# Start-up of the attention kernel: the ninth (softmax-sum) columns of the value operand are filled by the scalar engine, with the set-up semaphore counts and the scalar queue's first load rearranged

A Trainium2 kernel in raw Bass, reviewed for correctness before it was run.

## The reference

~~~python
import numpy as np
import jax
import jax.numpy as jnp
def _softmax(x, axis=-1):
    return jax.nn.softmax(x, axis=axis)
def _gelu(x):
    return jax.nn.gelu(x, approximate=True)
def _silu(x):
    return jax.nn.silu(x)
def _sigmoid(x):
    return jax.nn.sigmoid(x)
def _layernorm(x, axis=-1, eps=1e-05):
    m = jnp.mean(x, axis=axis, keepdims=True)
    v = jnp.var(x, axis=axis, keepdims=True)
    return (x - m) / jnp.sqrt(v + eps)
def _scatter_add(tgt, idx, src, axis=0):
    return tgt.at[idx].add(src)
def _segment_sum(src, seg, n):
    return jax.ops.segment_sum(src, seg, n)
kernel_name = 'mk_xattn_ffn_d2_seqx_r8_916309'
def setup_inputs(seed: int=0):
    np.random.seed(seed)
    _w = jnp.asarray
    def _rec_inputs():
        import jax
        import jax.numpy as jnp
        _rk = jax.random.key(seed)
        x = -0.0002928 + 1 * jax.random.normal(jax.random.fold_in(_rk, 1), (32, 64, 128), jnp.float32)
        _lenS = 64 - jax.random.randint(jax.random.fold_in(_rk, 7), (32,), 0, max(1, 64 // 4) + 1, jnp.int32)
        _lenS2 = 64 - jax.random.randint(jax.random.fold_in(_rk, 8), (32,), 0, max(1, 64 // 4) + 1, jnp.int32)
        _ctx_1024P = jax.random.normal(jax.random.fold_in(_rk, 11), (32, 16, 128), jnp.float32)
        _ctx_1024c = jax.random.dirichlet(jax.random.fold_in(_rk, 511), 0.3 * jnp.ones((16,), jnp.float32), (32, 64))
        _ctx_1024t = jnp.einsum('bsk,bkd->bsd', _ctx_1024c, _ctx_1024P)
        _ctx_1024t = _ctx_1024t * jax.lax.rsqrt(jnp.mean(jnp.square(_ctx_1024t)) + 1e-12) * 0.953939
        ctx_1024 = -1.39393e-06 + 0.999914 * (_ctx_1024t + 0.3 * jax.random.normal(jax.random.fold_in(_rk, 611), (32, 64, 128), jnp.float32))
        return (x, ctx_1024)
    x, ctx_1024 = _rec_inputs()
    def _L0_xattn_setup():
        import jax, jax.numpy as jnp
        import numpy as np
        EMBED_DIM = 128
        NUM_HEADS = 16
        HEAD_DIM = EMBED_DIM // NUM_HEADS
        WINDOW = 128
        key = jax.random.key(seed)
        ks = jax.random.split(key, 11)
        B, S, E = (2, 256, EMBED_DIM)
        scale = 1.0 / np.sqrt(E)
        inp = {'q': jax.random.normal(ks[0], (B, S, E), jnp.float32), 'k': jax.random.normal(ks[1], (B, S, E), jnp.float32), 'v': jax.random.normal(ks[2], (B, S, E), jnp.float32), 'Wq': jax.random.normal(ks[3], (E, E), jnp.float32) * scale, 'bq': jnp.zeros((E,), jnp.float32), 'Wk': jax.random.normal(ks[4], (E, E), jnp.float32) * scale, 'bk': jnp.zeros((E,), jnp.float32), 'Wv': jax.random.normal(ks[5], (E, E), jnp.float32) * scale, 'bv': jnp.zeros((E,), jnp.float32), 'Wo': jax.random.normal(ks[6], (E, E), jnp.float32) * scale, 'bo': jnp.zeros((E,), jnp.float32)}
        return inp
    _L0_xattn_all = _L0_xattn_setup()
    _L0_xattn_in = {k: v for k, v in _L0_xattn_all.items() if k in ('Wq', 'bq', 'Wk', 'bk', 'Wv', 'bv', 'Wo', 'bo')}
    del _L0_xattn_all
    def _L0_ffn_setup():
        import jax, jax.numpy as jnp
        import numpy as np
        B, S, D, M, E, K = (2, 256, 128, 176, 8, 2)
        key = jax.random.key(seed)
        k0, k1, k2, k3, k4 = jax.random.split(key, 5)
        scale = 0.02
        return {'x': jax.random.normal(k0, (B, S, D), dtype=jnp.float32), 'w_gate': jax.random.normal(k1, (D, E), dtype=jnp.float32) * scale, 'w_g': jax.random.normal(k2, (E, D, M), dtype=jnp.float32) * scale, 'w_u': jax.random.normal(k3, (E, D, M), dtype=jnp.float32) * scale, 'w_d': jax.random.normal(k4, (E, M, D), dtype=jnp.float32) * scale}
    _L0_ffn_all = _L0_ffn_setup()
    _L0_ffn_in = {k: v for k, v in _L0_ffn_all.items() if k in ('w_gate', 'w_g', 'w_u', 'w_d')}
    del _L0_ffn_all
    def _L1_xattn_setup():
        import jax, jax.numpy as jnp
        import numpy as np
        DIM = 128
        NUM_HEADS = 16
        HEAD_DIM = DIM // NUM_HEADS
        key = jax.random.key(seed)
        ks = jax.random.split(key, 11)
        B, N, C = (2, 256, DIM)
        s = 1.0 / np.sqrt(C)
        inp = {'q': jax.random.normal(ks[0], (B, N, C), jnp.float32), 'k': jax.random.normal(ks[1], (B, N, C), jnp.float32), 'v': jax.random.normal(ks[2], (B, N, C), jnp.float32), 'Wq': jax.random.normal(ks[3], (C, C), jnp.float32) * s, 'bq': jnp.zeros((C,), jnp.float32), 'Wk': jax.random.normal(ks[4], (C, C), jnp.float32) * s, 'bk': jnp.zeros((C,), jnp.float32), 'Wv': jax.random.normal(ks[5], (C, C), jnp.float32) * s, 'bv': jnp.zeros((C,), jnp.float32), 'Wo': jax.random.normal(ks[6], (C, C), jnp.float32) * s, 'bo': jnp.zeros((C,), jnp.float32)}
        return inp
    _L1_xattn_all = _L1_xattn_setup()
    _L1_xattn_in = {k: v for k, v in _L1_xattn_all.items() if k in ('Wq', 'bq', 'Wk', 'bk', 'Wv', 'bv', 'Wo', 'bo')}
    del _L1_xattn_all
    def _L1_ffn_setup():
        import jax, jax.numpy as jnp
        import numpy as np
        D_MODEL, D_FF, N_EXPERTS, TOP_K = (128, 512, 8, 2)
        key = jax.random.key(seed)
        k0, k1, k2, k3 = jax.random.split(key, 4)
        x = jax.random.normal(k0, (2, 256, D_MODEL), dtype=jnp.float32)
        gate_w = jax.random.normal(k1, (D_MODEL, N_EXPERTS), dtype=jnp.float32) * 0.02
        W1 = jax.random.normal(k2, (N_EXPERTS, D_MODEL, D_FF), dtype=jnp.float32) * 0.02
        b1 = jnp.zeros((N_EXPERTS, D_FF), dtype=jnp.float32)
        W2 = jax.random.normal(k3, (N_EXPERTS, D_FF, D_MODEL), dtype=jnp.float32) * 0.02
        b2 = jnp.zeros((N_EXPERTS, D_MODEL), dtype=jnp.float32)
        return {'x': x, 'gate_w': gate_w, 'W1': W1, 'b1': b1, 'W2': W2, 'b2': b2}
    _L1_ffn_all = _L1_ffn_setup()
    _L1_ffn_in = {k: v for k, v in _L1_ffn_all.items() if k in ('gate_w', 'W1', 'b1', 'W2', 'b2')}
    del _L1_ffn_all
    return {'x': x, 'ctx_1024': ctx_1024, 'L0_xattn_Wq': _L0_xattn_in['Wq'], 'L0_xattn_bq': _L0_xattn_in['bq'], 'L0_xattn_Wk': _L0_xattn_in['Wk'], 'L0_xattn_bk': _L0_xattn_in['bk'], 'L0_xattn_Wv': _L0_xattn_in['Wv'], 'L0_xattn_bv': _L0_xattn_in['bv'], 'L0_xattn_Wo': _L0_xattn_in['Wo'], 'L0_xattn_bo': _L0_xattn_in['bo'], 'L0_ffn_w_gate': _L0_ffn_in['w_gate'], 'L0_ffn_w_g': _L0_ffn_in['w_g'], 'L0_ffn_w_u': _L0_ffn_in['w_u'], 'L0_ffn_w_d': _L0_ffn_in['w_d'], 'L1_xattn_Wq': _L1_xattn_in['Wq'], 'L1_xattn_bq': _L1_xattn_in['bq'], 'L1_xattn_Wk': _L1_xattn_in['Wk'], 'L1_xattn_bk': _L1_xattn_in['bk'], 'L1_xattn_Wv': _L1_xattn_in['Wv'], 'L1_xattn_bv': _L1_xattn_in['bv'], 'L1_xattn_Wo': _L1_xattn_in['Wo'], 'L1_xattn_bo': _L1_xattn_in['bo'], 'L1_ffn_gate_w': _L1_ffn_in['gate_w'], 'L1_ffn_W1': _L1_ffn_in['W1'], 'L1_ffn_b1': _L1_ffn_in['b1'], 'L1_ffn_W2': _L1_ffn_in['W2'], 'L1_ffn_b2': _L1_ffn_in['b2']}
def reference(x, ctx_1024, L0_xattn_Wq, L0_xattn_bq, L0_xattn_Wk, L0_xattn_bk, L0_xattn_Wv, L0_xattn_bv, L0_xattn_Wo, L0_xattn_bo, L0_ffn_w_gate, L0_ffn_w_g, L0_ffn_w_u, L0_ffn_w_d, L1_xattn_Wq, L1_xattn_bq, L1_xattn_Wk, L1_xattn_bk, L1_xattn_Wv, L1_xattn_bv, L1_xattn_Wo, L1_xattn_bo, L1_ffn_gate_w, L1_ffn_W1, L1_ffn_b1, L1_ffn_W2, L1_ffn_b2):
    import jax
    import jax.numpy as jnp
    def _L0_xattn_ref(q, k, v, Wq, bq, Wk, bk, Wv, bv, Wo, bo):
        import jax, jax.numpy as jnp
        import numpy as np
        EMBED_DIM = 128
        NUM_HEADS = 16
        HEAD_DIM = EMBED_DIM // NUM_HEADS
        WINDOW = 128
        B, S, E = q.shape
        H, D = (NUM_HEADS, HEAD_DIM)
        Q = (q @ Wq.T + bq).reshape(B, S, H, D).transpose(0, 2, 1, 3)
        K = (k @ Wk.T + bk).reshape(B, S, H, D).transpose(0, 2, 1, 3)
        V = (v @ Wv.T + bv).reshape(B, S, H, D).transpose(0, 2, 1, 3)
        scores = jnp.einsum('bhqd,bhkd->bhqk', Q, K) / jnp.sqrt(jnp.float32(D))
        idx = jnp.arange(S)
        band = jnp.abs(idx[:, None] - idx[None, :]) <= WINDOW
        scores = jnp.where(band[None, None], scores, -jnp.inf)
        probs = jax.nn.softmax(scores, axis=-1)
        out = jnp.einsum('bhqk,bhkd->bhqd', probs, V)
        out = out.transpose(0, 2, 1, 3).reshape(B, S, E)
        return out @ Wo.T + bo
    def _L0_ffn_ref(x, w_gate, w_g, w_u, w_d):
        import jax, jax.numpy as jnp
        import numpy as np
        B, S, D, M, E, K = (2, 256, 128, 176, 8, 2)
        scores = x @ w_gate
        topk_scores, topk_idx = jax.lax.top_k(scores, K)
        topk_probs = jax.nn.softmax(topk_scores, axis=-1)
        gating = jnp.sum(jax.nn.one_hot(topk_idx, E, dtype=topk_probs.dtype) * topk_probs[..., None], axis=-2)
        hidden = jax.nn.silu(jnp.einsum('bsd,edm->ebsm', x, w_g)) * jnp.einsum('bsd,edm->ebsm', x, w_u)
        expert_out = jnp.einsum('ebsm,emd->ebsd', hidden, w_d)
        y = jnp.einsum('bse,ebsd->bsd', gating, expert_out)
        return y
    def _L1_xattn_ref(q, k, v, Wq, bq, Wk, bk, Wv, bv, Wo, bo):
        import jax, jax.numpy as jnp
        import numpy as np
        DIM = 128
        NUM_HEADS = 16
        HEAD_DIM = DIM // NUM_HEADS
        B, Nq, C = q.shape
        Nkv = k.shape[1]
        H, D = (NUM_HEADS, HEAD_DIM)
        qh = (q @ Wq.T + bq).reshape(B, Nq, H, D).transpose(0, 2, 1, 3)
        kh = (k @ Wk.T + bk).reshape(B, Nkv, H, D).transpose(0, 2, 1, 3)
        vh = (v @ Wv.T + bv).reshape(B, Nkv, H, D).transpose(0, 2, 1, 3)
        scale = D ** (-0.5)
        attn = jax.nn.softmax(jnp.einsum('bhqd,bhkd->bhqk', qh, kh) * scale, axis=-1)
        out = jnp.einsum('bhqk,bhkd->bhqd', attn, vh)
        out = out.transpose(0, 2, 1, 3).reshape(B, Nq, C)
        return out @ Wo.T + bo
    def _L1_ffn_ref(x, gate_w, W1, b1, W2, b2):
        import jax, jax.numpy as jnp
        import numpy as np
        D_MODEL, D_FF, N_EXPERTS, TOP_K = (128, 512, 8, 2)
        orig_shape = x.shape
        xf = x.reshape(-1, D_MODEL)
        n_tokens = xf.shape[0]
        router_logits = xf @ gate_w
        topk_vals, topk_idx = jax.lax.top_k(router_logits, TOP_K)
        topk_w = jax.nn.softmax(topk_vals, axis=-1)
        comb = jnp.zeros((n_tokens, N_EXPERTS), dtype=x.dtype)
        comb = comb.at[jnp.arange(n_tokens)[:, None], topk_idx].add(topk_w)
        h = jax.nn.gelu(jnp.einsum('nd,edf->enf', xf, W1) + b1[:, None, :], approximate=False)
        y = jnp.einsum('enf,efd->end', h, W2) + b2[:, None, :]
        out = jnp.einsum('ne,end->nd', comb, y)
        return out.reshape(orig_shape)
    x = x + _L0_xattn_ref(_layernorm(x, axis=-1), ctx_1024, ctx_1024, L0_xattn_Wq, L0_xattn_bq, L0_xattn_Wk, L0_xattn_bk, L0_xattn_Wv, L0_xattn_bv, L0_xattn_Wo, L0_xattn_bo)
    x = x + _L0_ffn_ref(_layernorm(x, axis=-1), L0_ffn_w_gate, L0_ffn_w_g, L0_ffn_w_u, L0_ffn_w_d)
    x = x + _L1_xattn_ref(_layernorm(x, axis=-1), ctx_1024, ctx_1024, L1_xattn_Wq, L1_xattn_bq, L1_xattn_Wk, L1_xattn_bk, L1_xattn_Wv, L1_xattn_bv, L1_xattn_Wo, L1_xattn_bo)
    x = x + _L1_ffn_ref(_layernorm(x, axis=-1), L1_ffn_gate_w, L1_ffn_W1, L1_ffn_b1, L1_ffn_W2, L1_ffn_b2)
    return x
_drawn_inputs = setup_inputs
def setup_inputs(seed=0):
    import zlib
    import numpy as np
    out = dict(_drawn_inputs(seed))
    spreads = {'L0_xattn_bq': (0.0, 0.404),
     'L0_xattn_bk': (0.0, 2.0),
     'L0_xattn_bv': (0.0, 0.1),
     'L0_xattn_bo': (0.0, 0.1),
     'L1_xattn_bq': (0.0, 1.211),
     'L1_xattn_bk': (0.0, 2.0),
     'L1_xattn_bv': (0.0, 0.372),
     'L1_xattn_bo': (0.0, 0.303),
     'L1_ffn_b1': (0.0, 0.696),
     'L1_ffn_b2': (0.0, 0.424)}
    factors = {'L0_ffn_w_gate': 8.0,
     'L0_ffn_w_g': 8.0,
     'L0_ffn_w_u': 8.0,
     'L0_ffn_w_d': 8.0,
     'L1_ffn_W1': 4.701}
    for name, (base, spread) in spreads.items():
        noise = np.random.default_rng([zlib.crc32(name.encode()), seed]).standard_normal(out[name].shape)
        drawn = base * np.exp(spread * noise) if base else spread * noise
        out[name] = jnp.asarray(drawn.astype(out[name].dtype))
    for name, factor in factors.items():
        out[name] = (out[name] * factor).astype(out[name].dtype)
    return out
~~~

## The kernel before

This version passed the check below.

Parts that the change does not touch are left out, as marked.

~~~python
import itertools
from contextlib import ExitStack
import numpy as np
import concourse.bass as bass
from concourse import mybir
F32 = mybir.dt.float32
F16 = mybir.dt.float16
BF16 = mybir.dt.bfloat16
U32 = mybir.dt.uint32
ALU = mybir.AluOpType
ACT = mybir.ActivationFunctionType
AX = mybir.AxisListType
P = 128
SEQ = 64
PER_TILE = P // SEQ
D = 128
HEADS = 16
HD = D // HEADS
PAIRS = HEADS // 2
QUADS = 4
QUAD = HEADS // QUADS
HALF = HEADS * SEQ // 2
VW = HD + 1
WV_PAD = 2 * (P + HD)
EXPERTS = 8
# ... lines 26 to 33 left out
G = 4
EPS = 1e-5
WSCALE = 1024.0
ASCALE = 16.0
ROW = D + 4
SLOTS = 2048
ST = 256
EARLY = 12
MT0 = 5
MT1 = 18
MT = MT0 + MT1
LOADS = 4
OUTS = 8
FILLS = 16
SORT_PARTS = ((0, 4), (4, 8), (8, 10), (10, EARLY), (EARLY, 16))
SUB_FROM = 8
LAST = 14
STORED = {8: 2, 9: 4, 10: 6, 11: 9, 12: 11, 13: 14, 14: 16, 15: 18, 16: 20}
AHEAD = {12: 1}
TABLE = 192
HI_ROW, LO_ROW = 0, 32
# ... lines 55 to 57 left out
def build(nc, a, out):
    tokens = a["x"].shape[0] * a["x"].shape[1]
    TILES = tokens // P
    GROUPS = TILES // G
    GT = G * P
    with ExitStack() as ctx:
        def sb(name, shape, dt):
            return ctx.enter_context(nc.sbuf_tensor(name, shape, dt))
        def sems(names, suffix=""):
            return {n: ctx.enter_context(nc.semaphore(n + suffix)) for n in names.split()}
        x = sb("x_res", [P, TILES, D], F32)
        mv = sb("mean_var", [P, TILES, 2], F32)
        rstd = sb("rstd", [P, TILES], F32)
        mv_now = sb("mv_now", [P, 2 * G, 2], F32)
        act_warm = sb("act_warm", [P, 2], F32)
        zero_eps = sb("zero_eps", [P, 2], F32)
        b1_now = sb("b1_now", [P, STEPS1, MT], F32)
        minus_half = sb("minus_half", [P, 1], F32)
        stats = sb("stats", [P, 2 * G, 6], F32)
        wait_carrier = sb("wait_carrier", [P, 2], F32)
        ident = sb("ident", [P, P], F32)
        ident16 = sb("ident16", [P, P], F16)
        iota8 = sb("iota8", [P, EXPERTS], F32)
        expert_rows = sb("expert_rows", [P, HID0], F16)
        two_rows = sb("two_rows", [P, P], F16)
        w_raw = sb("w_raw", [P, 8, P], F32)
        minus_ident16 = w_raw[:, 0, 0:P // 2].bitcast(F16)
        wT = sb("wT", [P, 2, 8, P], F16)
        wv_flat = [w_raw[:, 4 * l:4 * l + 4, :].rearrange("p n d -> p (n d)")[:, 64:64 + 2 * WV_PAD // 2].bitcast(F16) for l in range(2)]
        col_raw = sb("col_raw", [P, P], F32)
        cols = sb("cols", [P, P], F32)
        N_B1 = EXPERTS * STEPS1
        bias16 = sb("bias16", [P, 6], F32)
        bv_cols = sb("bv_cols", [P, 2, 2, 64], F16)
        bias_sum = sb("bias_sum", [33, 2, P], F32)
        bias_raw = sb("bias_raw", [33, 2, P], F32)
# ... lines 94 to 201 left out
        own, to_now = (carve([2, 2], F32) for n in range(2))
        assert used[0] <= comb_end
        used[0] = comb_end
        xT_now = fx[:, 0, 0:2 * P].rearrange("p (n k) -> p n k", n=2)
        xs_T = fx[:, 1, :].bitcast(F16).rearrange("p (m i k) -> p m i k", m=2, i=2)
        hid1 = area[:, 2048:6144].bitcast(F16).rearrange("p (n i k) -> p n i k", n=8, i=2)
        ys = [part[:, n, :, :] for part in (area[:, 6144:7168].rearrange("p (n h d) -> p n h d", n=4, h=2),
                                            fx[:, 2:4, :].rearrange("p g (m h d) -> p (g m) h d", m=2, h=2)) for n in range(4)]
        ps = ctx.enter_context(nc.psum_tensor("ps", [P, 8, 512], F32))
        half_bank = [ps[:, b, :].bitcast(F16) for b in range(8)]
        m_bank = ps[:, 7, 2 * P:2 * P + P // 2].bitcast(BF16)
        PARTS = ((0, 4), (4, 8), (8, 12), (12, 15), (15, 16))
        part_bank = (0, 1, 2, 3, 5)
        POOL_ROWS = 15
        s = sems("ld_x0 ld_x1 ld_x2 ld_x3 ld_c0 ld_c1 ld_c2 ld_c3 ld_w0 ld_w1 ld_k ld_s col_ps cols ids ones wt_ps wt_hi wt_lo ct_ps ct_hi ct_lo ng "
                 "small_hi small_lo zero st agg ag rs out_d ch0_in ch_in0 ch_in1 ch_hi ch_lo init bv bo_ps bo b2")
        KV = sems("k_ps k_hi k_lo v_ps v_hi v_lo kd0 kd1 xh xt_ps xt q_ps q_hi q_lo", "_kv")
        A = sems("s_half s_ps mx mh ml mt_ps mt fold ex p_ps p_hi p_sub p_f p_lo p_lop o_ps rd on ot_ps ot y_ps res", "_a")
        F = [sems("xh xt_ps xt_hi lg_ps lg top idx ex pr up act hi lo down "
                  + ("gu xd xt_lo oh cb c16 ct_ps ct_a ct_d res t1 gt", "sa a16 rk_ps rk bs place tbl b1_ps b1 slots_ps xs_hi xs_lo gate y "
                     "tok nm wq sc ld0 ld1 ld2 ld3 so0 so1 so2 so3 so4 so5 so6 so7 sum0 sum1 sum2 sum3 add")[l], f"_f{l}") for l in range(2)]
        LD = [F[1][f"ld{n}"] for n in range(LOADS)]
        SO = [F[1][f"so{n}"] for n in range(OUTS)]
        SUM = [F[1][f"sum{n}"] for n in range(GROUPS)]
        sorted_rows = nc.dram_tensor("sorted_rows", (EXPERTS * SLOTS + ST, ROW), U32).ap()
        expert_sums = nc.dram_tensor("expert_sums", (2 * SLOTS + MT * ST, D), F32).ap()
        w_in = [a["L0_ffn_w_g"].rearrange("e d m -> d e m"), a["L0_ffn_w_u"].rearrange("e d m -> d e m"),
                a["L0_ffn_w_d"].rearrange("e m d -> (e m) d").rearrange("(j p) d -> p j d", p=P)]
        w_out = [wg, wu, wd]
        chunks = [a["L1_ffn_W1"][e:e + 2].rearrange("e d f -> d e f") for e in range(0, EXPERTS, 2)]
        chunks += [a["L1_ffn_W2"][e:e + 2].rearrange("e (j p) d -> p (e j) d", p=P) for e in range(0, EXPERTS, 2)]
        CHUNK_STEPS = (2, 7, 12, 17)
        VALUES_AT = ((0,), (1,), (2, 3), (4, 5))
        PIECE_STEPS = tuple(range(1, 13))
        PIECES = len(PIECE_STEPS)
# ... lines 237 to 239 left out
        W_NAMES = [f"L{l}_xattn_W{n}" for l in range(2) for n in "qkvo"]
# ... lines 241 to 264 left out
        def _(sp):
# ... lines 266 to 273 left out
            for g in range(1, GROUPS):
                sp.dma_start(x[:, G * g:G * (g + 1), :], x_dram[:, G * g:G * (g + 1), :]).then_inc((s["ld_x0"], s["ld_x1"], s["ld_x2"], s["ld_x3"])[g], 16)
            def place_keys(l, part):
                n0, n1 = ((0, 1), (1, GROUPS))[part]
# ... lines 278 to 280 left out
                    sp.wait_ge(A["s_ps"], TILES)
                for n in range(QUADS):
                    for j in range(QUAD):
                        rows = slice(32 * n + HD * j, 32 * n + HD * j + HD)
                        sp.dma_start(keys[rows, :, j, r], k_T[rows, :, r]).then_inc((KV["kd0"], KV["kd1"])[part], 16)
            sp.wait_ge(s["ones"], 1)
            sp.dma_start(two_rows[:, :], a["two_rows"]).then_inc(s["ld_s"], 16)
            for n, name in enumerate(["L0_xattn_bo", "L1_xattn_bo"]):
                for r in (0, 32):
                    sp.dma_start(bias_raw[r:r + 1, n, :], a[name].rearrange("(o p) -> o p", o=1)).then_inc(s["ld_s"], 16)
            sp.dma_start(gate_raw[:, 0, :], a["L0_ffn_w_gate"]).then_inc(s["ld_s"], 16)
            sp.dma_start(gate_raw[:, 1, :], a["L1_ffn_gate_w"]).then_inc(s["ld_s"], 16)
            sp.dma_start(ones_raw, a["minus_ones"]).then_inc(s["ld_s"], 16)
            load_weights(1)
            sp.wait_ge(s["zero"], 2)
            sp.wait_ge(s["ones"], 5)
            place_keys(0, 0)
            for c in range(3):
                sp.dma_start(w_stage0[c].rearrange("p (a b) -> p a b", b=w_in[c].shape[2]), w_in[c]).then_inc(s["ch0_in"], 16)
            for dst, name in ((iota8, "iota8"), (expert_rows, "expert_rows"), (table, "table"), (before16, "before16"), (filler_rows, "filler")):
                sp.dma_start(dst[:, :], a[name]).then_inc(s["init"], 16)
            def load_chunk(c):
                sp.dma_start(w_stage[:, c % 2, :].rearrange("p (a b) -> p a b", b=chunks[c].shape[2]),
                             chunks[c]).then_inc((s["ch_in0"], s["ch_in1"])[c % 2], 16)
            load_chunk(0)
            load_chunk(1)
            place_keys(0, 1)
            sp.wait_ge(s["init"], 16 * 5)
            for n in range(FILLS):
                r = slice(EXPERTS * SLOTS // FILLS * n, EXPERTS * SLOTS // FILLS * (n + 1))
                sp.dma_start(sorted_rows[r, :].rearrange("(p m r) w -> p m (r w)", p=P, m=2), filler).then_inc(s["init"], 16)
            sp.dma_start(sorted_rows[EXPERTS * SLOTS:EXPERTS * SLOTS + ST, :].rearrange("(p r) w -> p (r w)", p=P),
                         filler_rows[:, 0:2 * ROW].bitcast(U32)).then_inc(s["init"], 16)
            sp.wait_ge(A["s_ps"], TILES)
            for r in (0, 32):
                sp.dma_start(b2_raw[r:r + 1, :, :], a["L1_ffn_b2"].rearrange("(o e) d -> o e d", o=1)).then_inc(s["b2"], 16)
            for c in range(2, len(chunks)):
                sp.wait_ge(s["ch_lo"], PIECES + 2 * (c - 1))
                load_chunk(c)
            place_keys(1, 0)
            place_keys(1, 1)
            sp.wait_ge(s["ch_lo"], PIECES + 2 * len(chunks))
            sp.dma_start(b1_rows, a["L1_ffn_b1"]).then_inc(s["b2"], 16)
            q = F[1]
            sp.wait_ge(q["tbl"], 2)
# ... lines 326 to 335 left out
                row = rows[j]
                sp.dma_start(slots32[:, j % LOADS, :, :].bitcast(U32), sorted_rows[bass.ds(row, ST), :].rearrange("(p h) w -> p h w", h=2)).then_inc(LD[j % LOADS], 16)
            for n in range(OUTS):
                sp.wait_ge(SO[n], 32 * len(range(n, MT, OUTS)))
            for g in range(GROUPS):
                sp.dma_start(sums[:, 0, G * g:G * (g + 1), :],
                             expert_sums[0:SLOTS, :].rearrange("(p t) d -> p t d", p=P)[:, G * g:G * (g + 1), :]).then_inc(SUM[g], 16)
            for g in range(GROUPS):
                for h in range(2):
                    t0 = G * g + 2 * h
                    sp.wait_ge(q["add"], (G + 2) * g + G + h + 1)
                    sp.dma_start(out_dram[:, t0:t0 + 2, :], x[:, t0:t0 + 2, :]).then_inc(s["out_d"], 16)
            sp.wait_ge(s["out_d"], 16 * 2 * GROUPS)
        @block.scalar
        def _(act):
            act.dma_start(x[:, 0:G, :], x_dram[:, 0:G, :]).then_inc(s["ld_x0"], 16)
            act.wait_ge(s["ones"], 1)
            for n, name in enumerate(["L0_xattn_bq", "L0_xattn_bk", "L0_xattn_bv", "L1_xattn_bq", "L1_xattn_bk", "L1_xattn_bv"]):
                act.dma_start(col_raw[N_B1 + n:N_B1 + n + 1, :], a[name].rearrange("(o p) -> o p", o=1)).then_inc(s["ld_k"], 16)
            def weights_high(l):
                act.wait_ge(s["wt_ps"], l + 1)
                nc.scalar.activation(wq32[:, l, :], ps[:, 6, 0:P], ACT.Copy, scale=ASCALE).then_inc(s["wt_hi"], 1)
                nc.scalar.activation(wo32[:, l, :], ps[:, 6, 3 * P:4 * P], ACT.Copy, scale=ASCALE).then_inc(s["wt_hi"], 1)
                nc.scalar.activation(wT[:, 0, 4 * l + 1:4 * l + 4, :], ps[:, 6, P:4 * P].rearrange("p (a b) -> p a b", a=3),
                                     ACT.Copy, scale=ASCALE).then_inc(s["wt_hi"], 1)
                act.wait_ge(s["wt_hi"], 4 * l + 3)
                act.wait_ge(s["zero"], 7 + l)
                own, turned = value_weights(l, 0)
                nc.scalar.activation(own, turned, ACT.Copy).then_inc(s["wt_hi"], 1)
            def keys_high(l, g):
                n = GROUPS * l + g
                act.wait_ge(KV["k_ps"], n + 1)
                nc.scalar.activation(k_T[:, 0, g * GT:(g + 1) * GT], ps[:, 2 + g % 2, :], ACT.Identity,
                                     bias=bias16[:, 3 * l + 1:3 * l + 2]).then_inc(KV["k_hi"], 1)
            def values_high(l, j):
                act.wait_ge(KV["v_ps"], 2 * GROUPS * l + j + 1)
                hi, lo, f = value_parts(j)
                nc.scalar.activation(hi, f, ACT.Copy).then_inc(KV["v_hi"], 1)
            def turned_queries(l, g):
                n = GROUPS * l + g
                act.wait_ge(KV["xt_ps"], n + 1)
                positive_wait(act, KV["q_ps"], n - 1)
                nc.scalar.activation(xT32[:, g % 2, :], ps[:, 6, :], ACT.Copy).then_inc(KV["xt"], 1)
            def queries_high(l, g):
                n = GROUPS * l + g
# ... lines 381 to 383 left out
            def split_high(n):
                c, r = n // 4, slice(n % 4 * HID0 // 4, (n % 4 + 1) * HID0 // 4)
                act.wait_ge(s["ch0_in"], 16 * 3)
                nc.scalar.activation(w_out[c][:, 0, r], w_stage0[c][:, r], ACT.Copy, scale=WSCALE).then_inc(s["ch_hi"], 1)
            def attention(l):
                q = A
                def step(t):
                    T = TILES * l + t
# ... lines 392 to 394 left out
                    if alive(t + 1):
                        act.wait_ge(q["p_ps"], 2 * T + 3)
                        positive_wait(act, q["o_ps"], T)
                        nc.scalar.activation(pT[:, (t + 1) % 2, 0, 0:4, :], ps[:, 4, :].rearrange("p (a b) -> p a b", a=4),
                                             ACT.Copy).then_inc(q["p_hi"], 1)
                    if alive(t + 2):
                        act.wait_ge(q["mt_ps"], T + 3)
                        positive_wait(act, q["fold"], 2 * T + 2)
                        nc.scalar.activation(m_T[:, t % 2, :], m_bank, ACT.Copy).then_inc(q["mt"], 1)
                    if alive(t + 1):
                        act.wait_ge(q["p_ps"], 2 * T + 4)
                        nc.scalar.activation(pT[:, (t + 1) % 2, 0, 4:8, :], ps[:, 5, :].rearrange("p (a b) -> p a b", a=4),
                                             ACT.Copy).then_inc(q["p_hi"], 1)
                    if alive(t - 1):
                        act.wait_ge(q["ot_ps"], T)
                        positive_wait(act, q["y_ps"], T - 2)
                        nc.scalar.activation(oT[:, (t - 1) % 2, :], ps[:, y_bank(l, t - 1), 0:P], ACT.Copy).then_inc(q["ot"], 1)
                    if l == 1 and alive(t - 3):
                        turned_rows(t - 3)
                    if alive(t + 2):
                        for h in range(2):
                            act.wait_ge(q["fold"], 2 * T + 5 + h)
                            positive_wait(act, q["p_ps"], 2 * T + 1 + h)
                            nc.scalar.activation(probs[:, t % 2, h * HALF:(h + 1) * HALF], ps[:, 2 * (t % 2) + h, :], ACT.Exp,
                                                 scale=float(HD) ** -0.5 / ASCALE ** 2).then_inc(q["ex"], 1)
                    if alive(t + 1) and turned_by_pe(l, t + 1):
                        act.wait_ge(q["p_sub"], t + 2 - SUB_FROM)
                        nc.scalar.activation(pT[:, (t + 1) % 2, 1, 4:8, :], ps[:, 5, :].rearrange("p (a b) -> p a b", a=4),
                                             ACT.Copy).then_inc(q["p_f"], 1)
                    elif alive(t + 1):
                        positive_wait(act, q["p_lop"], T)
                        nc.scalar.activation(p_f[:, (t + 1) % 2, :], ps[:, 5, :], ACT.Copy).then_inc(q["p_f"], 1)
                    if l == 1 and alive(t - 2):
                        rows_normalise(t - 2)
# ... lines 429 to 440 left out
            def turned_rows(j):
                q = F[1]
                act.wait_ge(q["xt_ps"], j + 1)
                positive_wait(act, q["lg_ps"], j - 1)
                nc.scalar.activation(xT_now[:, j % 2, :], ps[:, 6, 3 * P:4 * P], ACT.Copy).then_inc(q["xt_hi"], 1)
            def routing_high(q, p):
                t0, t1 = PARTS[p]
                act.wait_ge(q["xt_ps"], p + 1)
                nc.scalar.activation(xTa[:, 0, t0 * P:t1 * P], ps[:, part_bank[p], 0:(t1 - t0) * P], ACT.Copy).then_inc(q["xt_hi"], 1)
            def sort_rows():
                q = F[1]
# ... lines 452 to 459 left out
            def output_bias_rows():
                act.wait_ge(s["b2"], 32)
                nc.scalar.activation(b2_rows[0:1, :, :], b2_raw[0:1, :, :], ACT.Copy, scale=WSCALE)
                nc.scalar.activation(b2_hi[32:33, :, :], b2_raw[32:33, :, :], ACT.Copy, scale=WSCALE).then_inc(s["b2"], 1)
                act.wait_ge(s["b2"], 33)
                nc.scalar.activation(b2_raw[32:33, :, :], b2_raw[32:33, :, :], ACT.Copy, scale=WSCALE).then_inc(s["b2"], 1)
            def routing(l):
                q = F[l]
# ... lines 468 to 580 left out
        def _(pool):
# ... lines 582 to 590 left out
            def rstds(t, width, n, slot=0):
# ... lines 592 to 594 left out
                nc.gpsimd.tensor_scalar(mv[:, bass.ds(t, width), 0:1], mv_now[:, slot:slot + width, 0:1], -1.0, 0.0, ALU.mult, ALU.add).then_inc(s["ng"], width)
                pool.wait_ge(s["ag"], n + width)
                nc.gpsimd.tensor_tensor(rstd[:, bass.ds(t, width)], mv[:, bass.ds(t, width), 1:2].rearrange("p a o -> p (a o)"),
                                        minus_half[:, 0:1].broadcast_to([P, width]), ALU.pow).then_inc(s["rs"], width)
            def row_normalise(l, t):
                pool.wait_ge(s["rs"], 2 * l * TILES + G * (t // G + 1))
                pool.wait_ge(s["ng"], 2 * l * TILES + G * (t // G + 1))
                nc.gpsimd.tensor_scalar(fx[:, row_slot(l, t // G), (t % G) * P:(t % G + 1) * P], x[:, t, :], mv[:, t, 0:1], rstd[:, t:t + 1],
# ... lines 603 to 607 left out
            def attention(l):
                q = A
                def step(t):
                    T = TILES * l + t
                    if l == 1 and alive(t - 2):
                        j = t - 2
                        pool.wait_ge(s["ag"], j + 3 * TILES + 1)
                        nc.gpsimd.tensor_tensor(rstd[:, j:j + 1], mv[:, j, 1:2], minus_half[:, 0:1], ALU.pow).then_inc(s["rs"], 1)
                    if l == 0 and alive(t - 2):
                        j = t - 2
                        rstds(j, 1, j + TILES, j % 2)
                        if j < POOL_ROWS:
                            pool.wait_ge(s["rs"], j + (2 * l + 1) * TILES + 1)
                            pool.wait_ge(s["ng"], j + (2 * l + 1) * TILES + 1)
                            nc.gpsimd.tensor_scalar(rows_now[j // G][:, j % G * P:(j % G + 1) * P], x[:, j, :], mv[:, j, 0:1], rstd[:, j:j + 1],
# ... lines 623 to 656 left out
            def output_bias_rows():
                pool.wait_ge(s["rs"], 2 * TILES)
                pool.wait_ge(s["b2"], 34)
                nc.gpsimd.tensor_tensor(b2_rows[32:33, :, :], b2_raw[32:33, :, :], b2_hi[32:33, :, :], ALU.subtract).then_inc(s["b2"], 1)
                pool.wait_ge(s["b2"], 35)
            clear_value_weights(0)
            pool.wait_ge(s["zero"], 7)
            pool.wait_ge(s["ones"], 2)
            for g in range(GROUPS):
                rstds(G * g, G, G * g, g % 2 * G)
# ... lines 667 to 681 left out
            for t in range(TILES - G, TILES):
                row_normalise(1, t)
            pool.wait_ge(s["init"], 16 * (5 + FILLS + 1))
            nc.gpsimd.tensor_copy(rows32[:, :, D + 2], token_id).then_inc(F[1]["tok"], 1)
            attention(1)
# ... lines 687 to 691 left out
                pool.wait_ge(q["y"], j + 1)
                for h in range(2):
                    nc.gpsimd.indirect_dma_start(out=expert_sums, out_offset=bass.IndirectOffsetOnAxis(ap=to_row[:, j, h:h + 1], axis=0),
                                                 in_=ys[j % OUTS][:, h, :], in_offset=None).then_inc(SO[j % OUTS], 16)
        @block.vector
        def _(dve):
            def spread(t, slot):
                nc.vector.bn_stats(stats[:, slot, :], x[:, t, :]).then_inc(s["st"], 1)
            def mean_var(slot):
                nc.vector.bn_aggr(mv_now[:, slot, :], stats[:, slot, :]).then_inc(s["agg"], 1)
            nc.vector.memset(col_raw[:, :], 0.0).then_inc(s["ones"], 1)
            nc.vector.memset(zero_eps[:, 0:1], 0.0)
            nc.vector.memset(wait_carrier[:, :], 0.0).then_inc(s["ones"], 1)
            nc.vector.memset(zero_eps[:, 1:2], EPS).then_inc(s["ones"], 1)
            nc.vector.memset(bias_rows[:, :, :], 0.0).then_inc(s["ones"], 1)
            dve.wait_ge(s["ones"], 4)
            nc.vector.memset(m_cols[:, 0, :], 0.0)
            nc.vector.memset(m_cols[:, 1, :], 0.0)
            nc.vector.memset(keys[:, 0, :, :].rearrange("p j k -> p (j k)").bitcast(F32), 0.0).then_inc(s["ones"], 1)
            def weights_low(l):
                dve.wait_ge(s["wt_hi"], 4 * l + 3)
                nc.vector.scalar_tensor_tensor(wT[:, 1, 4 * l + 1:4 * l + 4, :].rearrange("p a b -> p (a b)"), ps[:, 6, P:4 * P], ASCALE,
                                               wT[:, 0, 4 * l + 1:4 * l + 4, :].rearrange("p a b -> p (a b)"),
                                               ALU.mult, ALU.subtract).then_inc(s["wt_lo"], 1)
                dve.wait_ge(s["zero"], 7 + l)
                own, high = value_weights(l, 1)[0], value_weights(l, 0)[1]
                for h in range(2):
                    f = ps[:, 6, 2 * P:3 * P].rearrange("p (a h v) -> p h a v", h=2, v=HD)[:, h]
                    op = nc.vector.scalar_tensor_tensor(own[:, h], f, ASCALE, high[:, h], ALU.mult, ALU.subtract)
                op.then_inc(s["wt_lo"], 1)
            def value_bias_columns():
                for l in range(2):
                    nc.vector.tensor_copy(bv_cols[:, l, 0, 0:64:32], bias16[:, 3 * l + 2:3 * l + 3].broadcast_to([P, 2])).then_inc(s["bv"], 1)
                dve.wait_ge(s["bv"], 2)
                for l in range(2):
                    nc.vector.tensor_tensor(bv_cols[:, l, 1, 0:64:32], bias16[:, 3 * l + 2:3 * l + 3].broadcast_to([P, 2]), bv_cols[:, l, 0, 0:64:32],
                                            ALU.subtract).then_inc(s["bv"], 1)
            def output_bias():
                dve.wait_ge(s["bo_ps"], 1)
                for r in (0, 32):
                    nc.vector.scalar_tensor_tensor(bias_sum[r:r + 1, :, :], bias_raw[r:r + 1, :, :], ASCALE ** 2,
                                                   ps[r:r + 1, 6, 0:2 * P].rearrange("p (l d) -> p l d", l=2), ALU.mult, ALU.add).then_inc(s["bo"], 1)
                dve.wait_ge(s["bo"], 2)
                nc.vector.tensor_copy(bias_rows[0:1, :, :], bias_sum[0:1, :, :]).then_inc(s["bo"], 1)
                nc.vector.tensor_copy(bias_hi[32:33, :, :], bias_sum[32:33, :, :]).then_inc(s["bo"], 1)
                dve.wait_ge(s["bo"], 4)
                nc.vector.tensor_tensor(bias_rows[32:33, :, :], bias_sum[32:33, :, :], bias_hi[32:33, :, :], ALU.subtract).then_inc(s["bo"], 1)
            def group_statistics(g):
                dve.wait_ge((s["ld_x0"], s["ld_x1"], s["ld_x2"], s["ld_x3"])[g], 16)
                positive_wait(dve, s["agg"], G * (g - 1))
                for t in range(G):
                    spread(G * g + t, g % 2 * G + t)
                dve.wait_ge(s["st"], G * g + G)
                positive_wait(dve, s["ng"], G * (g - 1))
                for t in range(G):
                    mean_var(g % 2 * G + t)
            def empty_columns():
                nc.vector.memset(vals[:, :, :, :, :, :, HD:VW].rearrange("p i t b a h o -> p (i t b a h) o"), 0.0).then_inc(s["ones"], 1)
            def ones_columns():
                dve.wait_ge(s["ones"], 6)
                for h2 in range(2):
                    r = slice(64 * h2, 64 * h2 + 64)
                    nc.vector.memset(vals[r, 0, :, :, :, h2, HD:VW].rearrange("p t b a o -> p (t b a) o"), 1.0).then_inc(s["ones"], 1)
            def identities():
                dve.wait_ge(s["ids"], 16)
                nc.vector.tensor_copy(ident16[:, :], ident[:, :])
                nc.vector.tensor_copy(identb[:, :], ident[:, :]).then_inc(s["ones"], 1)
            def small_operands():
                nc.vector.tensor_scalar(gate_w[:, 0, 0, :], gate_raw[:, 0, :], WSCALE, None, ALU.mult).then_inc(s["small_hi"], 1)
                dve.wait_ge(s["small_hi"], 1)
                nc.vector.scalar_tensor_tensor(gate_w[:, 0, 1, :], gate_raw[:, 0, :], WSCALE, gate_w[:, 0, 0, :],
                                               ALU.mult, ALU.subtract).then_inc(s["small_lo"], 1)
            def keys_low(l, g):
                dve.wait_ge(KV["k_hi"], GROUPS * l + g + 1)
                r = slice(g * GT, (g + 1) * GT)
                nc.vector.scalar_tensor_tensor(k_T[:, 1, r], ps[:, 2 + g % 2, :], bias16[:, 3 * l + 1:3 * l + 2], k_T[:, 0, r],
                                               ALU.add, ALU.subtract).then_inc(KV["k_lo"], 1)
            def values_low(l, j):
# ... lines 770 to 777 left out
            def attention(l):
# ... lines 779 to 781 left out
                def statistics(t):
                    dve.wait_ge(q["res"], TILES * l + t + 1)
                    positive_wait(dve, s["agg"], t + ((2 * l + 1) * TILES - 1))
                    spread(t, t % 2)
                    dve.wait_ge(s["st"], t + (2 * l + 1) * TILES + 1)
                    positive_wait(dve, s["ng"], min(t + ((2 * l + 1) * TILES - 1), 3 * TILES))
                    if l == 1:
                        positive_wait(dve, s["ag"], t + (3 * TILES - 1))
                    if l == 1:
                        positive_wait(dve, F[1]["nm"], t - 1)
                    mean_var(t % 2)
                    if l == 1:
                        dve.wait_ge(s["agg"], t + 3 * TILES + 1)
                        nc.vector.tensor_scalar(mv[:, t, 1:2], mv_now[:, t % 2, 1:2], EPS, None, ALU.add).then_inc(s["ag"], 1)
                def row_shift(t):
                    dve.wait_ge(s["rs"], t + 3 * TILES + 1)
                    nc.vector.scalar_tensor_tensor(shift[:, t:t + 1], mv_now[:, t % 2, 0:1], -1.0, rstd[:, t:t + 1],
                                                   ALU.mult, ALU.mult).then_inc(F[1]["nm"], 1)
                def outputs(t):
                    T, u = TILES * l + t + 1, t % 2
                    dve.wait_ge(q["o_ps"], T)
                    o = ps[:, out_bank(l, t), 0:PAIRS * PER_TILE * 2 * VW].rearrange("p (a b h v) -> p a b h v", b=2, h=2, v=VW)
                    nc.vector.reciprocal(rden[:, u, :].rearrange("p (a h) -> p a h", h=2), o[:, :, 0, :, HD]).then_inc(q["rd"], 1)
                    dve.wait_ge(q["rd"], T)
                    positive_wait(dve, q["ot_ps"], T - 2)
# ... lines 807 to 812 left out
                def first_low(t):
                    T = TILES * l + t
# ... lines 815 to 821 left out
                def step(t):
                    T = TILES * l + t
# ... lines 824 to 1067 left out
            def normalise(l, t):
                dve.wait_ge(s["rs"], t + (1 + (2 * l + 1) * TILES))
                dve.wait_ge(s["ng"], t + (1 + (2 * l + 1) * TILES))
                nc.vector.tensor_scalar(rows_now[t // G][:, t % G * P:(t % G + 1) * P], x[:, t, :], mv[:, t, 0:1], rstd[:, t:t + 1],
# ... lines 1072 to 1088 left out
            def experts0():
                q = F[0]
                nc.vector.memset(wait_carrier[:, :], 0.0).then_inc(q["res"], 1)
                for n in range(N0):
# ... lines 1093 to 1098 left out
                    for h in range(2):
                        if (n - h) % K0 in CHUNK_STEPS:
                            c = 4 * ((n - h) // K0) + CHUNK_STEPS.index((n - h) % K0)
                            dve.wait_ge(s["ch_hi"], PIECES + c + 1)
                            r = slice(h * M1, (h + 1) * M1)
                            nc.vector.scalar_tensor_tensor(w12[:, 1, c, r], w_stage[:, c % 2, r], WSCALE, w12[:, 0, c, r],
                                                           ALU.mult, ALU.subtract).then_inc(s["ch_lo"], 1)
                    if n > STEPS0 and (n - 4) % STEPS0 == 0:
                        residual0(n // STEPS0 - 1)
            def residual0(g):
# ... lines 1109 to 1114 left out
                dve.wait_ge(q["res"], g + 2)
                dve.wait_ge(s["agg"], n)
                for t in range(G):
                    spread(G * g + t, t)
                dve.wait_ge(s["st"], n + G)
                dve.wait_ge(s["ng"], n)
                for t in range(G):
# ... lines 1122 to 1163 left out
            group_statistics(0)
            weights_low(0)
            context_low(0)
            context_low(1)
            group_statistics(1)
            dve.wait_ge(s["cols"], 1)
            for g in range(GROUPS):
                keys_low(0, g)
                values_low(0, 2 * g)
                values_low(0, 2 * g + 1)
                if g + 2 < GROUPS:
                    group_statistics(g + 2)
                    context_low(g + 2)
                if g == 1:
                    value_bias_columns()
                if g == 2:
                    empty_columns()
                if g == 3:
                    ones_columns()
                    identities()
                    dve.wait_ge(s["ld_s"], 16 * (1 + 4 + 2 + 1))
                    nc.vector.tensor_copy(minus_ones[:, :], ones_raw).then_inc(s["ones"], 1)
                queries_low(0, g)
            weights_low(1)
            nc.vector.tensor_scalar(minus_ident16, ident[:, :], -1.0, None, ALU.mult)
            attention(0)
            routing(0)
            experts0()
            keys_low(1, 0)
            keys_low(1, 1)
            residual0(GROUPS - 1)
            keys_low(1, 2)
            keys_low(1, 3)
            for g in range(GROUPS):
# ... lines 1198 to 1205 left out
        def _(pe):
# ... lines 1207 to 1252 left out
                mm.then_inc(KV["xt_ps"], 1)
            def project_queries(l, g):
                n = GROUPS * l + g
                pe.wait_ge(KV["xt"], n + 1)
                positive_wait(pe, KV["q_lo"], n)
                pe.matmul(ps[:, 7, :], wq32[:, l, :], xT32[:, g % 2, :], start=True, stop=True).then_inc(KV["q_ps"], 1)
            def output_bias():
                pe.wait_ge(s["wt_lo"], 4)
                pe.wait_ge(s["bv"], 4)
                for l in range(2):
                    mm = three(ps[0:64, 6, l * P:(l + 1) * P], (bv_cols[:, l, 0, :], bv_cols[:, l, 1, :]), W(l, "o"))
                mm.then_inc(s["bo_ps"], 1)
            def attention(l):
                q = A
                if l == 0:
                    pe.wait_ge(s["ones"], 10)
                pe.wait_ge(KV["q_lo"], GROUPS * (l + 1))
                def turn_probs(t):
                        T = TILES * l + t - 1
                        for h in range(2):
                            pe.wait_ge(q["ex"], 2 * T + 3 + h)
                            if l == 1 and t == 0:
                                pe.wait_ge(KV["v_lo"], 2 * GROUPS * 2)
                            positive_wait(pe, (q["p_lo"], q["p_f"])[h], T + 1)
                            for n in range(4):
                                c = (4 * h + n) * P
                                mm = pe.matmul(ps[:, 4 + h, n * P:(n + 1) * P], probs[:, t % 2, c:c + P], ident[:, :], is_transpose=True,
                                               start=(n == 0), stop=(n == 3), skip_group_check=True)
                            mm.then_inc(q["p_ps"], 1)
                def take_upper(t):
                    pe.wait_ge(q["p_hi"], 2 * (TILES * l + t) + 2)
# ... lines 1284 to 1292 left out
                def weigh_values(t):
                    T = TILES * l + t
# ... lines 1295 to 1308 left out
                def step(t):
                    T = TILES * l + t
# ... lines 1311 to 1366 left out
                    if alive(t):
                        if l == 1 and alive(t - 3):
                            pe.wait_ge(F[1]["xt_hi"], t - 2)
                        if l == 0 and t == 0:
                            pe.wait_ge(s["bo"], 5)
                        weigh_values(t)
                def last_steps():
# ... lines 1374 to 1646 left out
def kernel(**inputs):
# ... lines 1648 to 1651 left out
    for name, value in {**inputs, **constants()}.items():
        v = np.ascontiguousarray(value)
        arrays[f"in_{name}"] = v
        args[name] = nc.dram_tensor(f"in_{name}", v.shape, mybir.dt.from_np(v.dtype), kind="ExternalInput").ap()
    out = nc.dram_tensor("out", inputs["x"].shape, F32, kind="ExternalOutput").ap()
# ... lines 1657 to 1660 left out
~~~

## The change

The ninth column of every value block holds ones for a head's own half of the partitions and zeros elsewhere, so the value matmul also yields the softmax denominators. The vector engine used to write these columns with three strided memsets inside its busy projection loop. Now it only builds a tiny `own_half` pattern at the start. The scalar engine, idle then, broadcasts that pattern and a zero into both planes of `vals` and signals a new semaphore, `ninth`. The small bias loads also go ahead of the first `x` group on the scalar queue, and the counts on `ones` are renumbered.

~~~diff
--- before.py
+++ after.py
@@ -74,8 +74,9 @@
         b1_now = sb("b1_now", [P, STEPS1, MT], F32)
         minus_half = sb("minus_half", [P, 1], F32)
         stats = sb("stats", [P, 2 * G, 6], F32)
         wait_carrier = sb("wait_carrier", [P, 2], F32)
+        own_half = sb("own_half", [P, 2], F32)
         ident = sb("ident", [P, P], F32)
         ident16 = sb("ident16", [P, P], F16)
         iota8 = sb("iota8", [P, EXPERTS], F32)
         expert_rows = sb("expert_rows", [P, HID0], F16)
@@ -213,9 +214,9 @@
         PARTS = ((0, 4), (4, 8), (8, 12), (12, 15), (15, 16))
         part_bank = (0, 1, 2, 3, 5)
         POOL_ROWS = 15
         s = sems("ld_x0 ld_x1 ld_x2 ld_x3 ld_c0 ld_c1 ld_c2 ld_c3 ld_w0 ld_w1 ld_k ld_s col_ps cols ids ones wt_ps wt_hi wt_lo ct_ps ct_hi ct_lo ng "
-                 "small_hi small_lo zero st agg ag rs out_d ch0_in ch_in0 ch_in1 ch_hi ch_lo init bv bo_ps bo b2")
+                 "small_hi small_lo zero st agg ag rs out_d ch0_in ch_in0 ch_in1 ch_hi ch_lo init bv bo_ps bo b2 ninth")
         KV = sems("k_ps k_hi k_lo v_ps v_hi v_lo kd0 kd1 xh xt_ps xt q_ps q_hi q_lo", "_kv")
         A = sems("s_half s_ps mx mh ml mt_ps mt fold ex p_ps p_hi p_sub p_f p_lo p_lop o_ps rd on ot_ps ot y_ps res", "_a")
         F = [sems("xh xt_ps xt_hi lg_ps lg top idx ex pr up act hi lo down "
                   + ("gu xd xt_lo oh cb c16 ct_ps ct_a ct_d res t1 gt", "sa a16 rk_ps rk bs place tbl b1_ps b1 slots_ps xs_hi xs_lo gate y "
@@ -292,9 +293,9 @@
             sp.dma_start(gate_raw[:, 1, :], a["L1_ffn_gate_w"]).then_inc(s["ld_s"], 16)
             sp.dma_start(ones_raw, a["minus_ones"]).then_inc(s["ld_s"], 16)
             load_weights(1)
             sp.wait_ge(s["zero"], 2)
-            sp.wait_ge(s["ones"], 5)
+            sp.wait_ge(s["ones"], 7)
             place_keys(0, 0)
             for c in range(3):
                 sp.dma_start(w_stage0[c].rearrange("p (a b) -> p a b", b=w_in[c].shape[2]), w_in[c]).then_inc(s["ch0_in"], 16)
             for dst, name in ((iota8, "iota8"), (expert_rows, "expert_rows"), (table, "table"), (before16, "before16"), (filler_rows, "filler")):
@@ -347,12 +348,17 @@
                     sp.dma_start(out_dram[:, t0:t0 + 2, :], x[:, t0:t0 + 2, :]).then_inc(s["out_d"], 16)
             sp.wait_ge(s["out_d"], 16 * 2 * GROUPS)
         @block.scalar
         def _(act):
-            act.dma_start(x[:, 0:G, :], x_dram[:, 0:G, :]).then_inc(s["ld_x0"], 16)
             act.wait_ge(s["ones"], 1)
             for n, name in enumerate(["L0_xattn_bq", "L0_xattn_bk", "L0_xattn_bv", "L1_xattn_bq", "L1_xattn_bk", "L1_xattn_bv"]):
                 act.dma_start(col_raw[N_B1 + n:N_B1 + n + 1, :], a[name].rearrange("(o p) -> o p", o=1)).then_inc(s["ld_k"], 16)
+            act.dma_start(x[:, 0:G, :], x_dram[:, 0:G, :]).then_inc(s["ld_x0"], 16)
+            act.wait_ge(s["ones"], 6)
+            ninth = [vals[:, i, :, :, :, :, HD:VW].rearrange("p t b a h o -> p (t b a) (h o)") for i in range(2)]
+            each = [P, TILES * PER_TILE * PAIRS, 2]
+            nc.scalar.activation(ninth[0], own_half[:, :].unsqueeze(1).broadcast_to(each), ACT.Copy).then_inc(s["ninth"], 1)
+            nc.scalar.activation(ninth[1], zero_eps[:, 0:1].unsqueeze(1).broadcast_to(each), ACT.Copy).then_inc(s["ninth"], 1)
             def weights_high(l):
                 act.wait_ge(s["wt_ps"], l + 1)
                 nc.scalar.activation(wq32[:, l, :], ps[:, 6, 0:P], ACT.Copy, scale=ASCALE).then_inc(s["wt_hi"], 1)
                 nc.scalar.activation(wo32[:, l, :], ps[:, 6, 3 * P:4 * P], ACT.Copy, scale=ASCALE).then_inc(s["wt_hi"], 1)
@@ -703,9 +709,13 @@
             nc.vector.memset(zero_eps[:, 0:1], 0.0)
             nc.vector.memset(wait_carrier[:, :], 0.0).then_inc(s["ones"], 1)
             nc.vector.memset(zero_eps[:, 1:2], EPS).then_inc(s["ones"], 1)
             nc.vector.memset(bias_rows[:, :, :], 0.0).then_inc(s["ones"], 1)
-            dve.wait_ge(s["ones"], 4)
+            nc.vector.memset(own_half[:, :], 0.0).then_inc(s["ones"], 1)
+            dve.wait_ge(s["ones"], 5)
+            for h in range(2):
+                op = nc.vector.memset(own_half[64 * h:64 * h + 64, h:h + 1], 1.0)
+            op.then_inc(s["ones"], 1)
             nc.vector.memset(m_cols[:, 0, :], 0.0)
             nc.vector.memset(m_cols[:, 1, :], 0.0)
             nc.vector.memset(keys[:, 0, :, :].rearrange("p j k -> p (j k)").bitcast(F32), 0.0).then_inc(s["ones"], 1)
             def weights_low(l):
@@ -744,15 +754,8 @@
                 dve.wait_ge(s["st"], G * g + G)
                 positive_wait(dve, s["ng"], G * (g - 1))
                 for t in range(G):
                     mean_var(g % 2 * G + t)
-            def empty_columns():
-                nc.vector.memset(vals[:, :, :, :, :, :, HD:VW].rearrange("p i t b a h o -> p (i t b a h) o"), 0.0).then_inc(s["ones"], 1)
-            def ones_columns():
-                dve.wait_ge(s["ones"], 6)
-                for h2 in range(2):
-                    r = slice(64 * h2, 64 * h2 + 64)
-                    nc.vector.memset(vals[r, 0, :, :, :, h2, HD:VW].rearrange("p t b a o -> p (t b a) o"), 1.0).then_inc(s["ones"], 1)
             def identities():
                 dve.wait_ge(s["ids"], 16)
                 nc.vector.tensor_copy(ident16[:, :], ident[:, :])
                 nc.vector.tensor_copy(identb[:, :], ident[:, :]).then_inc(s["ones"], 1)
@@ -1175,12 +1178,9 @@
                     group_statistics(g + 2)
                     context_low(g + 2)
                 if g == 1:
                     value_bias_columns()
-                if g == 2:
-                    empty_columns()
                 if g == 3:
-                    ones_columns()
                     identities()
                     dve.wait_ge(s["ld_s"], 16 * (1 + 4 + 2 + 1))
                     nc.vector.tensor_copy(minus_ones[:, :], ones_raw).then_inc(s["ones"], 1)
                 queries_low(0, g)
@@ -1264,9 +1264,10 @@
                 mm.then_inc(s["bo_ps"], 1)
             def attention(l):
                 q = A
                 if l == 0:
-                    pe.wait_ge(s["ones"], 10)
+                    pe.wait_ge(s["ones"], 9)
+                    pe.wait_ge(s["ninth"], 2)
                 pe.wait_ge(KV["q_lo"], GROUPS * (l + 1))
                 def turn_probs(t):
                         T = TILES * l + t - 1
                         for h in range(2):
~~~

## The check

The check is the build for the chip, then a run in the instruction-level simulator with its race detector on. The run must end, and the outputs must be finite and agree with the reference within bounds. The ways it can end:

A. it passes
B. a data race: two accesses to the same memory (SBUF, PSUM or DRAM) that nothing orders, a PSUM bank conflict among them
C. a semaphore race: a wait that different increments can meet, or an increment or clear that is not ordered with a wait and can change what the wait sees
D. deadlock or hang: instructions wait on each other for ever, whether the build finds the cycle, the simulator stops, or the run times out
E. NaN or inf turns up in an output or on the way
F. wrong values: finite, but they differ from the reference by more than the check allows
G. a read of memory that was never written or still holds another tile's data, or an access out of bounds
H. the build refuses the kernel: no space, an operand or instruction that the hardware rules do not allow, or a check of the builder such as low-precision accumulation
I. the chip stops the program with an error

## The review, before the run

**Counts on `ones`.** Only the vector engine increments it.
- The new order is `col_raw` 1, `wait_carrier` 2, `zero_eps[:, 1:2]` 3, `bias_rows` 4, `own_half` zero 5, the second half-memset 6, `keys` 7, `identities` 8, `minus_ones` 9.
- SP's `wait_ge(s["ones"], 7)` before `place_keys(0, 0)` therefore still means that the `keys` memset is done; it was 5 before.
- PE's `wait_ge(s["ones"], 9)` is the final total, where the old total was 10.
- Visible waits on 1 and 2 keep their meaning, because increments 1 to 4 are unchanged.
- A wait for 10 left in unseen code would hang. An unseen wait for 9, the old `identities`, would still be met.

**`own_half`.** The zero memset gives increment 5 and the vector engine waits for 5. It then writes 1.0 at rows 0-63 column 0 and rows 64-127 column 1. Only the last memset increments. The engine is in order, and `m_cols` before the `keys` increment already relied on the same pattern. The scalar engine reads after `wait_ge(s["ones"], 6)`.

**`zero_eps[:, 0:1]`.** Its memset has no increment of its own, but it precedes increment 2, so the wait for 6 covers it.

**Shapes.** `vals[:, i, ..., HD:VW]` has dimensions p t b a h o, with element steps 288, 144, 18 and 9 and o of size 1.
- `(t b a)` merges to step 18 with count 16·2·8 = 256. `(h o)` has step 9 and count 2.
- `each` is [128, 256, 2], which matches. `own_half.unsqueeze(1)` is [128, 1, 2] and broadcasts over 256. The zero source broadcasts over both dimensions.

**Values.** Plane 0 gets 1 exactly where the partition half equals h, as `ones_columns` did. Plane 1 is all zero, as `empty_columns` left it. 0 and 1 are exact in fp16, and `ACT.Copy` adds no error.

**Writers of `vals`.** The projected values go to the first eight columns through `value_parts`, from the scalar and vector engines. The ninth column has other bytes. The earlier version already let the vector engine write ninth columns while the scalar engine was writing values, and it passed, so strided neighbours are not reported as a race.

**Readers.** PE reads `vals` in `weigh_values`. Before that, `attention(0)` has `pe.wait_ge(s["ninth"], 2)`, and two activations increment `ninth` by 1 each. Both come from one in-order engine and nothing else touches that semaphore. Layer 1 inherits the order on PE. Any later reuse of `vals` that waits for PE is ordered after the scalar writes by transitivity.

**Deadlock.** The scalar engine's wait for 6 needs only opening memsets, whose sole wait is on the vector engine's own 5. The `x` load now follows a wait for `ones` ≥ 1, which the first memset meets unconditionally. `group_statistics(0)` still waits for `ld_x0` at 16.

**Resources.** Eight more bytes per partition are needed, plus one semaphore on about 152; of the 256 on the core some are reserved. No PSUM bank is involved. The memsets at partitions 0 and 64 have no inputs, so the Trainium skill's page "VectorE: DVE Perf Modes" gives no hang case for them.

**Least trusted place.** The columns are now written at the very start instead of at `g == 2`. If `vals` shared bytes with a start-up staging buffer, this would be a race. Its allocation is not shown. However, `values_high(0, 0)` already writes parts of it early, and the columns must survive the whole first FFN, so it is unlikely to be a view of a busy buffer. The old position fits load balance, since `g` 2 and 3 carry no statistics. SBUF space is the second unseen quantity.

Chances: A 87%, B 5%, C 1%, D 2%, E 0.5%, F 1%, G 1%, H 2%, I 0.5%.

Forecast: A

## The result

The version passed the check. It also gave the right result on a Trainium2 chip.

## Which parts matter

Each of these was run through the same check:

- the change without its part at lines 355 to 707 (from `def weights_high(l):`) of the kernel before: deadlocked ("DeadlockException: Deadlock detected! / simulate(): machine quiescent with 29 timeline(s) still parked — deadlock: /   core 0 I-2063: parked on SemWait { wait: SyncWait { sync_type: semaphore, id: 127, ant_name: Some("agg"), wait_mode: sem_ge_imm, wait_value: Some(4), wait_reg: None }, receive_overhead_ns: 8 }")
- the change without its part at lines 748 to 754 (from `def empty_columns():`) of the kernel before: passed the check

## Why

**Setup counts.** Counted in the order of the vector code, `ones` now goes as follows.
- 1 to 4: `col_raw`, `wait_carrier`, `zero_eps[:, 1:2]` and `bias_rows`.
- 5 and 6: the `own_half` zero, then its second half-memset.
- 7: `keys`.
- 8 and 9: `identities` and `minus_ones`.

SP's `sp.wait_ge(s["ones"], 7)` therefore still follows the `keys` memset, and PE's `pe.wait_ge(s["ones"], 9)` is the exact total. Had SP kept 5, the zero of `own_half` would have met that wait. The key DMAs would then have lost the order that this wait gives them against the `keys` memset (not run). Had PE kept 10, it could never pass (not run).

**The small pattern.** `dve.wait_ge(s["ones"], 5)` puts the zeroing of `own_half` before the two memsets of 1.0. Only the second of these carries the increment to 6. It follows the first in one in-order queue, so `act.wait_ge(s["ones"], 6)` covers both. The same wait covers `zero_eps[:, 0:1]`, whose memset has no increment but stands before the increment to 2.

**The column values.** `each` is [128, 256, 2], because 16 tiles, 2 halves and 8 pairs make 256. Each of the two views of `vals` has that shape. Column h of `own_half` is 1.0 on rows 64h to 64h + 63, the same rows that `ones_columns` used to set. Plane 1 is filled from a zero. The columns feed `nc.vector.reciprocal(rden...`, so a wrong pattern could have spoilt softmax denominators.

**Reader against writer.** `pe.wait_ge(s["ninth"], 2)` needs both activations, and each adds 1. The two activations also stand before all other scalar computation shown, so later scalar increments may already order PE behind them. No run removes only this wait, so whether it is needed is open.

**The moved load.** `act.dma_start(x[:, 0:G, :], ...)` is the only printed source of `ld_x0`, since SP's loop starts at group 1. It now follows `act.wait_ge(s["ones"], 1)`, which the first memset satisfies with no wait of its own. It also stands before the wait for 6.

**The run that deadlocked.** The part left out is the insertion in front of `def weights_high(l):` together with the `own_half` memsets. That insertion contains the new place of the `x` load, while the deletion of its old place stayed in. Group 0 then has no load at all.

In code order, `group_statistics(0)` waits for `ld_x0` at 16 before its four `mean_var` calls, which would bring `agg` to 4. The Pool code has `rstds(G * g, G, G * g, g % 2 * G)`, whose first trip asks for four statistics. Pool then waits for the vector engine, and the vector engine waits for a load that nobody issues.

This fits the reported wait for `agg` at 4. That Pool is the parked instruction is inferred, because the line with that wait is left out. That version also holds none of the two increments of `ninth` and only seven of the nine of `ones`, so PE's two waits could not have been met even with the load in place.

**The run that passed.** Leaving out the deletion at `def empty_columns():` keeps two functions that nothing calls. That deletion is tidying, and the run says nothing about the counts.

**Not settled.** The deadlock shows that the removed lines are needed as a group, not which of them alone. The allocation of `vals` is left out, so its freedom from overlap at the earlier write time rests on the passing run. No timing is shown.

## On a chip

For this version the question is answered as far as one result goes: it also gave the right result on a Trainium2 chip. Neither that nor the simulator pass shows whether the move saved time. The first half-memset of `own_half` has no increment of its own, so its visibility to the scalar engine rests on in-order completion of vector instructions, which the code assumes and the passing runs do not contradict.

## The review in hindsight

The forecast was right. The deciding step was the full recount of `ones`, from 1 to 9, with each printed wait matched to what it is meant to follow, together with the two increments of `ninth` against a wait for 2. The deadlock paragraph also picked out the dependence of `group_statistics(0)` on `ld_x0`, the best reading of what stopped the run with the insertion left out.

Two flaws are real but small. The review considered unseen waits for 9 and 10. It did not consider unseen waits for 5 to 8, which would now be met by other instructions than before; a wait for 5 meant for `keys` would be released by the zero of `own_half`. The figure "about 152" for the semaphores was given without showing the count.

The concern about where `vals` lies was fairly marked as unseen, and the passing run closes it for this version.

## What to carry to other kernels

When increments are added to or removed from a shared counting semaphore, recount it from the first increment and check every wait for the event it should follow, not only for being reachable. When a load moves within a queue, check that it is still issued exactly once and that nothing before it in its new place depends on it: the run that lost this load, along with the new set-up writes, deadlocked and reported a different semaphore, `agg`. A run that leaves out several edits together and fails shows that the group is needed, not which line.
